# A change to a kernel

A Trainium2 kernel in raw Bass. Each change is traced through the code before it is run; then its result is given, and at the end why.

## The inputs

From the reference program:

~~~python
kernel_name = 'mk_flamingo_gated_d1_seqx_r2_0164e8'
~~~

The reference program's inputs, by name, type and shape:

~~~text
x: float32 [4, 2048, 512]
ctx_768: float32 [4, 77, 384]
g_xattn: float32 [1]
g_ffn: float32 [1]
L0_xattn_Wq: float32 [512, 1024]
L0_xattn_Wk: float32 [384, 1024]
L0_xattn_Wv: float32 [384, 1024]
L0_xattn_Wo: float32 [1024, 512]
L0_xattn_bo: float32 [512]
L0_ffn_W: float32 [8, 512, 512]
L0_ffn_b: float32 [8, 512]
L0_ffn_logits: float32 [8]
L0_ffn_u: float32 [8]
~~~

## The kernel

This version passes the check below. Parts that the changes do not touch are left out, as marked.

~~~python
from contextlib import ExitStack
import concourse.bass as bass
from concourse import mybir
ALU = mybir.AluOpType
ACT = mybir.ActivationFunctionType
AX = mybir.AxisListType
F32 = mybir.dt.float32
F16 = mybir.dt.float16
U32 = mybir.dt.uint32
P = 128
HEADS = 16
DH = 64
# ... lines 13 to 15 left out
PROB_BITS = 14
WF_BITS = 13
FLOOR = 1e-15
def flamingo_layer(nc, x, ctx_in, g_xattn, g_ffn, wq, wk, wv, wo, bo, ffn_w, ffn_b, logits, u, out):
    B, SQ, D = x.shape
    _, J, CD = ctx_in.shape
    ID = HEADS * DH
    HJ = HEADS * J
    NOPS = ffn_w.shape[0]
    KT = D // P
    CT = CD // P
    HP = ID // P
    BJ = B * J
    NQ = SQ // P
    NC = -(-HJ // P)
    PW = 2 * J
# ... lines 32 to 38 left out
    HB = 512 // J
    BANKS = [(h, min(h + HB, HEADS)) for h in range(0, HEADS, HB)]
# ... lines 41 to 44 left out
    with ExitStack() as stack:
        def sb(name, shape, dt=F32):
            return stack.enter_context(nc.sbuf_tensor(name, shape, dt))
        def sem(name):
            return stack.enter_context(nc.semaphore(name))
# ... lines 50 to 61 left out
        a_split = [folded(k) for k in range(KT)]
# ... lines 63 to 79 left out
        wv_raw = c.take(CT * ID).rearrange("p (k n) -> p k n", k=CT)
        ctx_raw = c.take(B * CD)[0:J, :].rearrange("p (b n) -> p b n", b=B)
        assert c.at <= SLOT_WORDS
        c.at = SLOT_WORDS
        wf_raw = c.take(KT * D).rearrange("p (k n) -> p k n", k=KT)
        c.at = 2 * SLOT_WORDS
        wk_raw = c.take(CT * ID).rearrange("p (k n) -> p k n", k=CT)
        ctxT = c.take(CT * BJ).rearrange("p (k n) -> p k n", k=CT)
        v_stage = [c.take(2 * BJ).rearrange("p (e n) -> p e n", e=2)]
        assert c.at <= 3 * SLOT_WORDS
        c.at = 3 * SLOT_WORDS
        wq_raw = c.take(KT * ID).rearrange("p (k n) -> p k n", k=KT)
        v_stage.append(c.take(2 * BJ).rearrange("p (e n) -> p e n", e=2))
        assert c.at <= 4 * SLOT_WORDS
# ... lines 94 to 99 left out
        c.at = 3 * D
        vT = c.take(HP * BJ).rearrange("p (h n) -> p h n", h=HP)
        assert c.at <= 8 * D
        c.at = 3 * D
        k_stage = c.take(2 * BJ).rearrange("p (e n) -> p e n", e=2)
        assert c.at <= 5 * D
        late = sb("late", [P, HP * D + HP * BJ])
        c = Carve(late)
        kT = c.take(HP * BJ).rearrange("p (h n) -> p h n", h=HP)
        wqT = c.take(HP * D).rearrange("p (h n) -> p h n", h=HP)
# ... lines 110 to 115 left out
        assert c.at <= HP * D + HP * BJ
        pT_last = fold_area[:, 0:KEYS // 2].bitcast(F16).rearrange("p (c n) -> p c n", n=P)
        ident = sb("ident", [P, P])
        pick_area = sb("pick_area", [P, 88])
        pick, pick_idx = pick_area[0:1, 0:80], pick_area[0:1, 80:88].bitcast(U32)
        cst = sb("cst", [P, 32])
# ... lines 122 to 129 stand in the diff
            return red[:, FROM[m] + n:FROM[m] + n + 1]
        def parts_of(m):
            return red[:, FROM[m]:FROM[m] + PARTS[m] + 1]
# ... lines 133 to 139 left out
        banks = stack.enter_context(nc.psum_tensor("banks", [P, 8, 512], F32))
        s_ps = [banks[:, 0:3, :], banks[:, 5:8, :]]
        o_ps, f_ps = banks[:, 3, :], banks[:, 4, :]
        ctx_loaded, wf_loaded, small_loaded, gates_loaded, bias_loaded, wf_reloaded = (
            sem("ctx_loaded"), sem("wf_loaded"), sem("small_loaded"), sem("gates_loaded"), sem("bias_loaded"), sem("wf_reloaded"))
        wv_loaded, wo_loaded, wq_loaded, wk_loaded = ([sem(f"{w}_loaded{n}") for n in range(2)] for w in ("wv", "wo", "wq", "wk"))
        ident_zero, ident_ready, floor_set, consts_set, pads_set = (
            sem("ident_zero"), sem("ident_ready"), sem("floor_set"), sem("consts_set"), sem("pads_set"))
        ctxT_done, ctxT_copied = sem("ctxT_done"), sem("ctxT_copied")
        v_done, v_copied, v_scaled, v_scaled_end = sem("v_done"), sem("v_copied"), sem("v_scaled"), sem("v_scaled_end")
        k_done, k_copied = sem("k_done"), sem("k_copied")
# ... lines 151 to 157 stand in the diff
        v_staged, v_stage_hi, v_stage_lo = sem("v_staged"), sem("v_stage_hi"), sem("v_stage_lo")
        k_staged, k_stage_hi, k_stage_lo = sem("k_staged"), sem("k_stage_hi"), sem("k_stage_lo")
        vw_turned = [sem(f"vw_turned{t}") for t in range(KT)]
        pick_step, idx_ready, gate_ready = sem("pick_step"), sem("idx_ready"), sem("gate_ready")
        exp_scale_ready, o_scale_ready, f_scale_ready, bias_ready = (
            sem("exp_scale_ready"), sem("o_scale_ready"), sem("f_scale_ready"), sem("bias_ready"))
        x_loaded = [sem(f"x_loaded{r}") for r in range(B)]
        turn_due = sem("turn_due")
        out_stored = [sem(f"out_stored{r}") for r in range(2)]
        x_stats, x_var, ve1_ready, x_rstd, xn_ready, res_ready = (
            sem("x_stats"), sem("x_var"), sem("ve1_ready"), sem("x_rstd"), sem("xn_ready"), sem("res_ready"))
        x_hi, x_lo, xT_turned = sem("x_hi"), sem("x_lo"), sem("xT_turned")
        s_done, mx_ready, shifted, exp_done = sem("s_done"), sem("mx_ready"), sem("shifted"), sem("exp_done")
        sum_ready, rsum_ready, p_ready, p_hi, p_lo, pT_turned, pad_zeroed = (
            sem("sum_ready"), sem("rsum_ready"), sem("p_ready"), sem("p_hi"), sem("p_lo"), sem("pT_turned"), sem("pad_zeroed"))
        p_tail, pT_parts = sem("p_tail"), [sem(f"pT_part{i}") for i in range(3)]
        o_done, x2_ready, x2_stats, x2_var, ve2_ready, x2_rstd, x2n_ready, x2b_ready = (
            sem("o_done"), sem("x2_ready"), sem("x2_stats"), sem("x2_var"), sem("ve2_ready"), sem("x2_rstd"), sem("x2n_ready"), sem("x2b_ready"))
        x2_hi, x2_lo, x2T_turned, x2T_high, f_done, out_ready = (
            sem("x2_hi"), sem("x2_lo"), sem("x2T_turned"), sem("x2T_high"), sem("f_done"), sem("out_ready"))
# ... lines 178 to 190 left out
        def is_first(q, b):
            return isinstance(q, int) and (q, b) == (0, 0)
# ... lines 193 to 195 left out
        EARLY = BANKS[1][1] * J // P
        def pieces_done(q, b, piece):
            return nth(q, b) + (1 if positive(q, b, 1) else 0) + pieces(q, b).index(piece) + 1
        def heads_of(piece):
            return BANKS[piece[0]][0], BANKS[piece[1] - 1][1]
# ... lines 201 to 206 left out
        def o_place(q, b):
            return banks[:, 0, :] if near_last(q, b, 1) else o_ps
        def f_place(q, b):
            return banks[:, 5, :] if near_last(q, b, 1) else f_ps
        def steps(eng, step):
# ... lines 212 to 214 left out
                for n in range(B):
                    step(*tile(q, FIRST % B, n))
# ... lines 217 to 243 stand in the diff
            return stage.rearrange("p e (b j) -> p e b j", b=B)
        def pair_of_heads(cols):
            return cols.rearrange("p b (e j) -> p e b j", e=2)
        def one_bank(first, e, start, stop):
            return banks[:, first + e, 0:BJ].rearrange("p (b j) -> p b j", b=B)[:, :, start:stop]
        LAST_LOWS = [(0, 0, BODY - (HP - 1) * PW, LOW), (0, BODY - (HP - 1) * PW, J, TAIL),
                     (1, 0, BODY + TH - (HJ - J), TAIL), (1, BODY + TH - (HJ - J), J, LOW + TAIL - TH)]
        def low(lo, value, scale, hi):
            return nc.vector.scalar_tensor_tensor(out=lo, in0=value, scalar=scale, in1=hi, op0=ALU.mult, op1=ALU.subtract)
        @block.sync
        def _(sp):
# ... lines 255 to 272 stand in the diff
            for r in range(2):
                sp.dma_start(xin[:, r, :], x[r, 0:P, :]).then_inc(x_loaded[r], 16)
# ... lines 275 to 277 left out
            def turn_x(q1, b1):
                due(x_lo, nth(q1, b1) + 1)
                if positive(q1, b1, 2):
                    due(s_done, nth(q1, b1, len(BANKS)) - len(BANKS))
# ... lines 282 to 286 left out
            def turn_values(t, start=0, stop=B):
# ... lines 288 to 290 left out
                sp.wait_ge(v_stage_lo, staged_before((t + 1) * HP))
                if t == 0:
                    sp.wait_ge(v_done, HP)
                    sp.wait_ge(ctxT_done, B)
                if t == 1:
                    sp.wait_ge(parts_ready[WF], 1)
                if t >= 2:
                    sp.wait_ge(v_stage_lo, staged_before(UNITS))
                    sp.wait_ge(k_done, HP)
                if t == 3:
                    sp.wait_ge(wqT_done, HP)
                    sp.wait_ge(parts_ready[WQ], 2)
# ... lines 303 to 311 left out
            sp.dma_start(bias[:, 0, :], bo.rearrange("(a n) -> a n", a=1).to_broadcast([P, D])).then_inc(bias_loaded, 16)
            sp.dma_start(bias[:, 1, :], ffn_b[bass.ds(op, 1), :].to_broadcast([P, D])).then_inc(bias_loaded, 16)
            sp.dma_start(wf_again, ffn_w[bass.ds(op, 1), :, :].rearrange("o (k p) n -> p (o k) n", p=P)).then_inc(wf_reloaded, 16)
            def step(q, b):
# ... lines 316 to 347 left out
                if valid(q):
# ... lines 349 to 362 left out
                    due(p_lo, pieces_done(q, b, last))
# ... lines 364 to 371 left out
        def _(pool):
            nc.gpsimd.memset(ident[:, :], 0.0).then_inc(ident_zero, 1)
            pool.wait_ge(ident_zero, 1)
            nc.gpsimd.affine_select(out=ident[:, :], in_=ident[:, :], compare_op=ALU.not_equal, fill=1.0, base=0,
                                    pattern=[[-1, P]], channel_multiplier=1).then_inc(ident_ready, 1)
            pool.dma_start(gate_in[:, 0:1], g_xattn.rearrange("(a n) -> a n", a=1).to_broadcast([P, 1])).then_inc(gates_loaded, 16)
            pool.dma_start(gate_in[:, 1:2], g_ffn.rearrange("(a n) -> a n", a=1).to_broadcast([P, 1])).then_inc(gates_loaded, 16)
# ... lines 379 to 389 left out
                    pool.wait_ge(out_ready, nth(q1, b1) - 3)
                nc.gpsimd.tensor_tensor(res[:, b1, :], xin[:, b1, :], bias[:, 0, :], ALU.add).then_inc(res_ready, 1)
# ... lines 392 to 398 stand in the diff
                nc.gpsimd.tensor_copy(hi, value).then_inc(v_stage_hi, 1)
# ... lines 400 to 406 stand in the diff
                if k < KT - 1:
                    pool.wait_ge(vw_turned[k], 16 * B)
                pool.wait_ge(k_staged, n + 1)
                nc.gpsimd.tensor_copy(hi, value).then_inc(k_stage_hi, 1)
                pool.wait_ge(k_stage_hi, n + 1)
# ... lines 412 to 421 stand in the diff
            def weights_low():
                pool.wait_ge(wf_hi, 1)
# ... lines 424 to 447 left out
                    pool.wait_ge(x2_lo if is_last(q2, b2) else x2n_ready, nth(q2, b2) + 1)
                    nc.gpsimd.tensor_tensor(res[:, b2, :], res[:, b2, :], bias[:, 1, :], ALU.add).then_inc(x2b_ready, 1)
# ... lines 450 to 455 stand in the diff
                               banks[:, b, 0:CT * J].rearrange("p (k n) -> p k n", k=CT)).then_inc(ctxT_copied, 1)
            act.wait_ge(small_loaded, 32)
# ... lines 458 to 463 left out
            nc.scalar.activation(pick[0:1, 48:56], pick[0:1, 40:48], ACT.Ln, scale=-1.0).then_inc(pick_step, 1)
            act.wait_ge(gates_loaded, 32)
            nc.scalar.activation(gates, gate_in, ACT.Tanh).then_inc(gate_ready, 1)
            def x_high(q1, b1):
                act.wait_ge(xn_ready, nth(q1, b1) + 1)
# ... lines 469 to 477 stand in the diff
            def copy_q(n):
# ... lines 479 to 485 stand in the diff
                u = t * HP + h
                act.wait_ge(vwT_done, 2 * (u + 1))
                if staged(u):
                    n = staged_before(u)
                    if n >= 2:
                        act.wait_ge(v_stage_lo, n - 1)
                    nc.scalar.copy(v_stage[n % 2], banks[:, value_bank(u):value_bank(u) + 2, 0:BJ]).then_inc(v_staged, 1)
                else:
                    nc.scalar.copy(pair_of_heads(slots[t][:, :, h * PW:(h + 1) * PW]), pair_banks(value_bank(u))).then_inc(vwT_hi, 1)
            for t in range(KT):
# ... lines 496 to 505 stand in the diff
                if k < KT - 1:
                    act.wait_ge(vw_turned[k], 16 * B)
# ... lines 508 to 525 stand in the diff
            def step(q, b):
                q1, b1 = tile(q, b, 1)
                q2, b2 = tile(q, b, -2)
                if valid(q2):
# ... lines 530 to 532 left out
                    nc.scalar.activation(x2s[:, 0, :], x2n, ACT.Copy, scale=2.0 ** XN_BITS).then_inc(x2_hi, 1)
                first = is_first(q, b)
# ... lines 535 to 538 left out
                if valid(q):
                    exponentials(q, b, 1)
                    exponentials(q, b, 2)
                    *_, last = pieces(q, b)
                    for piece in pieces(q, b):
                        probs_high(q, b, piece)
                    act.wait_ge(p_hi, pieces_done(q, b, last))
                    nc.scalar.copy(ps.rearrange("p (s n) -> p s n", s=2)[:, :, HJ:HJ + TH],
                                   ps[:, BODY:HJ].rearrange("p (s n) -> p s n", s=2)).then_inc(p_tail, 1)
                if first:
                    act.wait_ge(bias_loaded, 32)
                    act.wait_ge(gate_ready, 1)
                    for k in range(2):
                        nc.scalar.activation(bias[:, k, :], bias[:, k, :], ACT.Copy, scale=gates[:, k:k + 1]).then_inc(bias_ready, 1)
                if isinstance(q, int) and (q, b) == (0, 1):
                    act.wait_ge(wf_reloaded, 16)
                    act.wait_ge(scale_f_ready, 1)
                    nc.scalar.activation(wf_again, wf_again, ACT.Copy, scale=scale_f).then_inc(wf_scaled, 1)
                    act.wait_ge(wf_scaled, 1)
                    nc.scalar.copy(wf_split[:, 0, :, :], wf_again).then_inc(wf_hi, 1)
            NB = len(BANKS)
            def exponentials(q, b, k):
                cols = slice(BANKS[k][0] * J, BANKS[k][1] * J)
                act.wait_ge(shifted, nth(q, b, NB) + k + 1)
                nc.scalar.activation(probs[:, cols], probs[:, cols], ACT.Exp, scale=exp_scale).then_inc(exp_done, 1)
            def probs_high(q, b, piece):
                h0, h1 = heads_of(piece)
# ... lines 566 to 573 left out
                nc.scalar.activation(ps[:, h0 * J:h1 * J], probs[:, h0 * J:h1 * J], ACT.Copy,
                                     scale=2.0 ** PROB_BITS).then_inc(p_hi, 1)
            steps(act, step)
        @block.vector
        def _(dve):
# ... lines 579 to 591 left out
            def part(m, n, data):
                return nc.vector.tensor_reduce(part_of(m, n), data, AX.XY, ALU.max, apply_absolute_value=True).then_inc(parts_ready[m], 1)
            def largest(m):
                dve.wait_ge(parts_ready[m], PARTS[m])
                nc.vector.reduce_max(amax[:, m:m + 1], parts_of(m), AX.X).then_inc(amax_ready[m], 1)
            def power_of_two(m, bank, at=0):
                dve.wait_ge(amax_spread[m], 1)
                nc.vector.reduce_max(top[:, m:m + 1], banks[:, bank, at:at + P], AX.X).then_inc(pow_step[m], 1)
                dve.wait_ge(pow_step[m], 1)
                nc.vector.tensor_scalar(pow2[:, m:m + 1].bitcast(U32), top[:, m:m + 1].bitcast(U32), 0x7F800000, None,
                                        ALU.bitwise_and).then_inc(pow_step[m], 1)
                dve.wait_ge(pow_step[m], 2)
                nc.vector.reciprocal(rcp[:, m:m + 1], pow2[:, m:m + 1]).then_inc(pow_step[m], 1)
# ... lines 605 to 609 left out
            def x_normalized(q1, b1):
                dve.wait_ge(x_rstd, nth(q1, b1) + 1)
                nc.vector.tensor_scalar(xn, xin[:, b1, :], mv1[:, 0:1], rstd1, ALU.subtract, ALU.mult).then_inc(xn_ready, 1)
            def x_low(q1, b1):
                dve.wait_ge(x_hi, nth(q1, b1) + 1)
# ... lines 615 to 621 stand in the diff
            dve.wait_ge(floor_set, 1)
            value_part(0)
            for n in range(2):
                dve.wait_ge(wo_loaded[n], 16)
                part(WO, n, wo_raw[:, n * HP // 2:(n + 1) * HP // 2, :])
# ... lines 627 to 645 stand in the diff
                if staged(u):
                    return
                first = value_bank(u)
                dve.wait_ge(vwT_hi, highs_after(u))
                if h < HP - 1:
                    cols = slice(h * PW, (h + 1) * PW)
                    nc.vector.tensor_tensor(pair_of_heads(slots[t][:, :, LOW + h * PW:LOW + (h + 1) * PW]), pair_banks(first),
                                            pair_of_heads(slots[t][:, :, cols]), ALU.subtract).then_inc(vwT_lo, 1)
# ... lines 654 to 657 left out
                                                slots[t][:, :, key + start:key + stop], ALU.subtract).then_inc(vwT_lo, 1)
            for t in range(KT):
# ... lines 660 to 703 stand in the diff
                    if v == 2:
                        x_low(0, 0)
                        x_moments(0, 1)
                    if v == 3:
                        dve.wait_ge(x_stats, 2)
# ... lines 709 to 715 stand in the diff
                                           in1=pow2[:, WQ:WQ + 1], op0=ALU.mult, op1=ALU.mult).then_inc(exp_scale_ready, 1)
            nc.vector.scalar_tensor_tensor(out=back_o, in0=pow2[:, VV:VV + 1], scalar=back * 2.0 ** -PROB_BITS,
                                           in1=pow2[:, WO:WO + 1], op0=ALU.mult, op1=ALU.mult).then_inc(o_scale_ready, 1)
            dve.wait_ge(gate_ready, 1)
            nc.vector.scalar_tensor_tensor(out=f_scale, in0=pow2[:, WF:WF + 1], scalar=2.0 ** (-WF_BITS - XN_BITS),
                                           in1=gates[:, 1:2], op0=ALU.mult, op1=ALU.mult).then_inc(f_scale_ready, 1)
            dve.wait_ge(o_scale_ready, 1)
            nc.vector.tensor_tensor(o_scale, back_o, gates[:, 0:1], ALU.mult).then_inc(o_scale_ready, 1)
            NB = len(BANKS)
            def by_head(ap):
                return ap.rearrange("p (h n) -> p h n", n=J)
            def step(q, b):
# ... lines 728 to 731 left out
                def maxima(k):
                    h0, h1 = BANKS[k]
                    dve.wait_ge(s_done, nth(q, b, NB) + k + 1)
                    nc.vector.reduce_max(mx[:, h0:h1], by_head(s_ps[b % 2][:, k, 0:(h1 - h0) * J]), AX.X).then_inc(mx_ready, 1)
                def shift(k):
                    h0, h1 = BANKS[k]
                    dve.wait_ge(mx_ready, nth(q, b, NB) + k + 1)
                    nc.vector.tensor_tensor(by_head(probs[:, h0 * J:h1 * J]), by_head(s_ps[b % 2][:, k, 0:(h1 - h0) * J]),
                                            mx[:, h0:h1].unsqueeze(2).to_broadcast([P, h1 - h0, J]), ALU.subtract).then_inc(shifted, 1)
                def softmax(piece):
                    h0, h1 = heads_of(piece)
                    there = pieces_done(q, b, piece)
                    values, factors = by_head(probs[:, h0 * J:h1 * J]), rsum[:, h0:h1]
                    dve.wait_ge(exp_done, nth(q, b, NB) + piece[1])
                    nc.vector.reduce_sum(sums[:, h0:h1], values, AX.X).then_inc(sum_ready, 1)
                    dve.wait_ge(sum_ready, there)
                    nc.vector.reciprocal(factors, sums[:, h0:h1]).then_inc(rsum_ready, 1)
                    dve.wait_ge(rsum_ready, there)
                    nc.vector.tensor_tensor(values, values, factors.unsqueeze(2).to_broadcast([P, h1 - h0, J]),
                                            ALU.mult).then_inc(p_ready, 1)
                def probs_low(piece):
                    h0, h1 = heads_of(piece)
                    dve.wait_ge(p_hi, pieces_done(q, b, piece))
                    low(ps[:, LOW + h0 * J:LOW + h1 * J], probs[:, h0 * J:h1 * J], 2.0 ** PROB_BITS,
                        ps[:, h0 * J:h1 * J]).then_inc(p_lo, 1)
                def output(q3=q3, b3=b3):
# ... lines 758 to 763 left out
                    nc.vector.scalar_tensor_tensor(out=outb[:, b3 % 2, :], in0=f_place(q3, b3), scalar=f_scale, in1=res[:, b3, :],
                                                   op0=ALU.mult, op1=ALU.add).then_inc(out_ready, 1)
                def attention_sum():
# ... lines 767 to 770 left out
                    nc.vector.scalar_tensor_tensor(out=res[:, bp, :], in0=o_place(qp, bp), scalar=o_scale, in1=res[:, bp, :],
                                                   op0=ALU.mult, op1=ALU.add).then_inc(x2_ready, 1)
# ... lines 773 to 791 left out
                if valid(q2):
                    dve.wait_ge(x2_rstd, nth(q2, b2) + 1)
                    nc.vector.tensor_scalar(x2n, res[:, b2, :], mv2[:, 0:1], rstd2, ALU.subtract, ALU.mult).then_inc(x2n_ready, 1)
# ... lines 795 to 808 left out
                if valid(q):
                    *early, last = pieces(q, b)
                    for piece in early:
                        softmax(piece)
                    softmax(last)
# ... lines 814 to 828 left out
        def _(pe):
            def split_products(ps, lhs, rhs, first, last):
# ... lines 831 to 836 stand in the diff
                for k in range(CT):
                    mm = nc.tensor.transpose(banks[:, b, k * J:(k + 1) * J], ctx_raw[:, b, k * P:(k + 1) * P], ident[0:J, 0:J])
                mm.then_inc(ctxT_done, 1)
            pe.wait_ge(ctxT_copied, B)
# ... lines 841 to 867 stand in the diff
            def query_turned(n):
                if n == 0:
                    for half in range(2):
                        pe.wait_ge(wq_loaded[half], 16)
                for h in (2 * n, 2 * n + 1):
                    for k in range(KT):
                        mm = nc.tensor.transpose(banks[:, query_bank(n) + h % 2, k * P:(k + 1) * P],
                                                 wq_raw[:, k, h * P:(h + 1) * P], ident[:, :])
                    mm.then_inc(wqT_done, 1)
            def value_bank_free(u):
                if staged(u):
# ... lines 879 to 895 stand in the diff
                    nc.tensor.matmul(banks[:, first + e, 0:BJ], weights[rows, h, t * P:(t + 1) * P], data[rows, h, :],
                                     start=True, stop=True).then_inc(done, 1)
# ... lines 898 to 953 stand in the diff
                    mm.then_inc(s_done, 1)
            def attention(q, b):
                *early, last = pieces(q, b)
                turned = probs_place(q, b)
                turns = 16 if not positive(q, b, 1) else 32
                if early:
                    for s in range(2):
                        pe.wait_ge(pT_parts[s], turns)
                else:
                    pe.wait_ge(pT_turned, nth(q, b, 16) + 16)
                if positive(q, b, 1):
# ... lines 965 to 971 stand in the diff
                    if early and ch == EARLY:
                        pe.wait_ge(pT_parts[2], turns)
# ... lines 974 to 979 left out
            def ffn(q, b):
# ... lines 981 to 986 left out
                elif not near_last(q, b, 1):
                    pe.wait_ge(out_ready, nth(q, b) - (1 if is_last(q, b) else 0))
                turned, place = x2_place(q, b), f_place(q, b)
                if is_last(q, b):
                    for k in range(KT):
                        for r in range(2):
                            nc.tensor.matmul(place, turned[:, 0, k, :], wf_split[:, r, k, :], start=k == 0 and r == 0, stop=False)
                    pe.wait_ge(x2T_turned, nth(q, b, 16) + 16)
                    for k in range(KT):
                        mm = nc.tensor.matmul(place, turned[:, 1, k, :], wf_split[:, 0, k, :], start=False, stop=k == KT - 1)
                else:
                    for k in range(KT):
                        mm = split_products(place, lambda s: turned[:, s, k, :], lambda s: wf_split[:, s, k, :], k == 0, k == KT - 1)
# ... lines 1000 to 1032 left out
~~~

## The check

Each version is built for the chip and then run in the instruction-level simulator with its race detector on. The run must end, and the outputs must be finite and agree with the reference within bounds. A version can fail by a data race, a semaphore race, a deadlock, NaN or inf, wrong values, a read of memory that it has not written, or a refusal by the build. The simulator fills memory that was never written with NaN and refuses most reads of bytes that still belong to an earlier tile.

## Change 1, to the kernel above

~~~diff
--- before.py
+++ after.py
@@ -122,8 +122,8 @@
         stats = sb("stats", [P, 64])
         red = sb("red", [P, 64])
         VV, WO, KK, WQ, WF = range(5)
-        FROM = [0, 5, 8, 13, 16]
-        PARTS = [4, 2, 4, 2, 1]
+        FROM = [0, 6, 9, 14, 17]
+        PARTS = [5, 2, 4, 2, 1]
         amax, top, pow2, rcp = red[:, 20:25], red[:, 25:30], red[:, 30:35], red[:, 35:40]
         scale_v, scale_q, scale_f, back_o = red[:, 40:41], red[:, 41:42], red[:, 42:43], red[:, 43:44]
         def part_of(m, n):
@@ -151,7 +151,7 @@
         parts_ready, amax_ready, amax_spread, pow_step = (
             [sem(f"{w}{m}") for m in range(5)] for w in ("parts_ready", "amax_ready", "amax_spread", "pow_step"))
         scale_v_ready, scale_q_ready, scale_f_ready = sem("scale_v_ready"), sem("scale_q_ready"), sem("scale_f_ready")
-        wqT_done, wqT_copied, k_scaled = sem("wqT_done"), sem("wqT_copied"), sem("k_scaled")
+        wqT_done, wqT_copied, k_scaled = sem("wqT_done"), sem("wqT_copied"), [sem(f"k_scaled{n}") for n in range(2)]
         wf_scaled, wf_hi, wf_lo = sem("wf_scaled"), sem("wf_hi"), sem("wf_lo")
         a_done, a_hi, a_lo = sem("a_done"), sem("a_hi"), sem("a_lo")
         vwT_done, vwT_hi, vwT_tail, vwT_lo = sem("vwT_done"), sem("vwT_hi"), sem("vwT_tail"), sem("vwT_lo")
@@ -217,27 +217,45 @@
             for n in range(FIRST + LOOPS * B, NT + 3):
                 step(*tile(0, 0, n))
         UNITS = KT * HP
-        V_BANKS = [0, 4, 2]
-        A_BANKS = [6, 0, 4, 2]
+        ROUND = [0, 4, 6, 2]
         LOWS = 4
+        SPREAD_AT = 512 - P
         STAGED_EACH = 5
-        Q_AFTER = [9, 14, 19, 23]
-        K_AFTER = Q_AFTER[:3]
-        K_ORDER = [*range(KT - 2), KT - 1, KT - 2]
+        VISITS = [7, 12, 17, 22]
+        V_GROUPS = [(0, 2), (2, 4), (4, 6), (6, 7), (7, 8)]
+        K_ORDER = [KT - 1, *range(KT - 1)]
+        def value_place(u):
+            return u + 2 * sum(u > w for w in VISITS)
+        def query_place(n):
+            return value_place(VISITS[n]) + 1
+        def project_place(n):
+            return query_place(n) + 1
+        def key_place(v):
+            return UNITS + 2 * len(VISITS) + v
+        def pair_at(place):
+            return ROUND[place % len(ROUND)]
+        def value_bank(u):
+            return pair_at(value_place(u))
+        def key_bank(v):
+            return pair_at(key_place(v))
+        def query_bank(n):
+            return pair_at(query_place(n))
         def k_bank(h):
-            return 2 + h if h < 2 else 6 + h % 2
+            return 2 + h if h < 2 else pair_at(project_place(h // 2 - 1)) + h % 2
         def staged(u):
-            return u % STAGED_EACH == STAGED_EACH - 1
+            return u % STAGED_EACH == 4
         def staged_before(u):
             return u // STAGED_EACH
-        def value_bank(u):
-            return V_BANKS[(u + sum(u > w for w in Q_AFTER)) % 3]
-        def query_bank(n):
-            return V_BANKS[(Q_AFTER[n] + 1 + n) % 3]
         def highs_after(u):
             return u + 1 - staged_before(u + 1)
         def lows_after(u):
             return highs_after(u) + (u + 1) // HP * (LOWS - 1)
+        def key_staged(v):
+            return v % STAGED_EACH == 3
+        def key_staged_before(v):
+            return (v + 1) // STAGED_EACH
+        def key_highs_after(v):
+            return v + 1 - key_staged_before(v + 1)
         def pair_banks(first):
             return banks[:, first:first + 2, 0:BJ].rearrange("p e (b j) -> p e b j", b=B)
         def pair_of_stage(stage):
@@ -255,18 +273,16 @@
             sp.dma_start(ctx_raw, ctx_in.rearrange("b j d -> j b d")).then_inc(ctx_loaded, 16)
             sp.dma_start(pick[0:1, 0:NOPS], logits.rearrange("(a n) -> a n", a=1)).then_inc(small_loaded, 16)
             sp.dma_start(pick[0:1, 8:8 + NOPS], u.rearrange("(a n) -> a n", a=1)).then_inc(small_loaded, 16)
-            for n in range(2):
-                cols = slice(n * ID // 2, (n + 1) * ID // 2)
-                sp.dma_start(wv_raw[:, :, cols], wv.rearrange("(k p) n -> p k n", p=P)[:, :, cols]).then_inc(wv_loaded[n], 16)
+            sp.dma_start(wv_raw[:, :, ID // 2:ID], wv.rearrange("(k p) n -> p k n", p=P)[:, :, ID // 2:ID]).then_inc(wv_loaded[1], 16)
             for n in range(2):
                 rows = slice(n * HP // 2, (n + 1) * HP // 2)
                 sp.dma_start(wo_raw[:, rows, :], wo.rearrange("(h p) n -> p h n", p=P)[:, rows, :]).then_inc(wo_loaded[n], 16)
+            for n in range(2):
+                cols = slice(n * ID // 2, (n + 1) * ID // 2)
+                sp.dma_start(wk_raw[:, :, cols], wk.rearrange("(k p) n -> p k n", p=P)[:, :, cols]).then_inc(wk_loaded[n], 16)
             sp.wait_ge(idx_ready, 1)
             op = sp.value_load(pick_idx[0:1, 0:1], min_val=0, max_val=NOPS - 1)
             sp.dma_start(wf_raw, ffn_w[bass.ds(op, 1), :, :].rearrange("o (k p) n -> p (o k) n", p=P)).then_inc(wf_loaded, 16)
-            for n in range(2):
-                cols = slice(n * ID // 2, (n + 1) * ID // 2)
-                sp.dma_start(wk_raw[:, :, cols], wk.rearrange("(k p) n -> p k n", p=P)[:, :, cols]).then_inc(wk_loaded[n], 16)
             for n in range(2):
                 rows = slice(n * KT // 2, (n + 1) * KT // 2)
                 sp.dma_start(wq_raw[:, rows, :], wq.rearrange("(k p) n -> p k n", p=P)[:, rows, :]).then_inc(wq_loaded[n], 16)
@@ -392,7 +408,7 @@
             for t in range(KT):
                 nc.gpsimd.memset(slots[t].rearrange("p b (s n) -> p (b s) n", s=2)[:, :, BODY + TAIL + TH:LOW], 0.0).then_inc(pads_set, 1)
             def staged_value(n):
-                t, h = divmod((n + 1) * STAGED_EACH - 1, HP)
+                t, h = divmod(n * STAGED_EACH + 4, HP)
                 value = pair_of_stage(v_stage[n % 2])
                 hi, lo = (pair_of_heads(slots[t][:, :, at + h * PW:at + (h + 1) * PW]) for at in (0, LOW))
                 pool.wait_ge(v_staged, n + 1)
@@ -400,7 +416,7 @@
                 pool.wait_ge(v_stage_hi, n + 1)
                 nc.gpsimd.tensor_tensor(lo, value, hi, ALU.subtract).then_inc(v_stage_lo, 1)
             def staged_key(n):
-                turn, h = divmod((n + 1) * STAGED_EACH - 1, HP)
+                turn, h = divmod(n * STAGED_EACH + 3, HP)
                 k = K_ORDER[turn]
                 value = pair_of_stage(k_stage)
                 hi, lo = (pair_of_heads(a_split[k][:, s, :, h * PW:(h + 1) * PW]) for s in range(2))
@@ -412,10 +428,10 @@
                 nc.gpsimd.tensor_tensor(lo, value, hi, ALU.subtract).then_inc(k_stage_lo, 1)
             for n in range(staged_before(UNITS)):
                 staged_value(n)
-                if n == 3:
+                if n == 4:
                     x_scale(0, 0)
             x_scale(0, 1)
-            for n in range(staged_before(UNITS)):
+            for n in range(key_staged_before(UNITS)):
                 staged_key(n)
             pool.wait_ge(a_done, 2 * UNITS)
             nc.gpsimd.memset(ps.rearrange("p (s n) -> p s n", s=2)[:, :, BODY + TAIL + TH:LOW], 0.0).then_inc(pad_zeroed, 1)
@@ -450,6 +466,7 @@
             steps(pool, step)
         @block.scalar
         def _(act):
+            act.dma_start(wv_raw[:, :, 0:ID // 2], wv.rearrange("(k p) n -> p k n", p=P)[:, :, 0:ID // 2]).then_inc(wv_loaded[0], 16)
             for b in range(B):
                 act.wait_ge(ctxT_done, b + 1)
                 nc.scalar.copy(ctxT[:, :, b * J:(b + 1) * J],
@@ -469,9 +486,9 @@
                 if positive(q1, b1, 1):
                     act.wait_ge(xT_turned, nth(q1, b1, 16))
                 nc.scalar.activation(xs[:, 0, :], xn, ACT.Copy, scale=2.0 ** XN_BITS).then_inc(x_hi, 1)
-            for h in range(0, HP, 2):
-                act.wait_ge(v_done, h + 2)
-                nc.scalar.copy(vT[:, h:h + 2, :], banks[:, h:h + 2, 0:BJ]).then_inc(v_copied, 1)
+            for h0, h1 in V_GROUPS:
+                act.wait_ge(v_done, h1)
+                nc.scalar.copy(vT[:, h0:h1, :], banks[:, h0:h1, 0:BJ]).then_inc(v_copied, 1)
             def copy_k(h):
                 act.wait_ge(k_done, h + 2)
                 nc.scalar.copy(kT[:, h:h + 2, :], banks[:, k_bank(h):k_bank(h) + 2, 0:BJ]).then_inc(k_copied, 1)
@@ -479,7 +496,7 @@
                 act.wait_ge(wqT_done, 2 * n + 2)
                 nc.scalar.copy(wqT[:, 2 * n:2 * n + 2, :], banks[:, query_bank(n):query_bank(n) + 2, :]).then_inc(wqT_copied, 1)
             act.wait_ge(scale_v_ready, 1)
-            act.wait_ge(v_copied, HP // 2)
+            act.wait_ge(v_copied, len(V_GROUPS))
             nc.scalar.activation(vT[:, 5:HP, :], vT[:, 5:HP, :], ACT.Copy, scale=scale_v).then_inc(v_scaled_end, 1)
             copy_k(0)
             def value_high(t, h):
@@ -496,10 +513,14 @@
                 for h in range(HP):
                     value_high(t, h)
                     u = t * HP + h
-                    if u in Q_AFTER:
-                        copy_q(Q_AFTER.index(u))
-                    if u in K_AFTER:
-                        copy_k(2 * K_AFTER.index(u) + 2)
+                    if u in VISITS:
+                        n = VISITS.index(u)
+                        copy_q(n)
+                        if n < len(VISITS) - 1:
+                            copy_k(2 * n + 2)
+                    if u == VISITS[3] + 3:
+                        act.wait_ge(scale_q_ready, 1)
+                        nc.scalar.activation(kT[:, 0:HP // 2, :], kT[:, 0:HP // 2, :], ACT.Copy, scale=scale_q).then_inc(k_scaled[0], 1)
                 act.wait_ge(vwT_hi, highs_after((t + 1) * HP - 1))
                 nc.scalar.copy(slots[t][:, :, LOW + BODY:LOW + BODY + TAIL], slots[t][:, :, BODY:HJ]).then_inc(vwT_tail, 1)
             for turn, k in enumerate(K_ORDER):
@@ -508,18 +529,18 @@
                 for h in range(HP):
                     v = turn * HP + h
                     act.wait_ge(a_done, 2 * (v + 1))
-                    if staged(v):
-                        n = staged_before(v)
+                    if key_staged(v):
+                        n = key_staged_before(v)
                         if n:
                             act.wait_ge(k_stage_lo, n)
-                        nc.scalar.copy(k_stage, banks[:, A_BANKS[v % 4]:A_BANKS[v % 4] + 2, 0:BJ]).then_inc(k_staged, 1)
+                        nc.scalar.copy(k_stage, banks[:, key_bank(v):key_bank(v) + 2, 0:BJ]).then_inc(k_staged, 1)
                     else:
-                        nc.scalar.copy(pair_of_heads(a_split[k][:, 0, :, h * PW:(h + 1) * PW]), pair_banks(A_BANKS[v % 4])).then_inc(a_hi, 1)
+                        nc.scalar.copy(pair_of_heads(a_split[k][:, 0, :, h * PW:(h + 1) * PW]), pair_banks(key_bank(v))).then_inc(a_hi, 1)
                     if v == 1:
                         x_high(0, 0)
-                    if v == 15:
+                    if v == 20:
                         x_high(0, 1)
-            act.wait_ge(k_stage_lo, staged_before(UNITS))
+            act.wait_ge(k_stage_lo, key_staged_before(UNITS))
             for r in range(2, B):
                 act.dma_start(xin[:, r, :], x[r, 0:P, :]).then_inc(x_loaded[r], 16)
             act.wait_ge(exp_scale_ready, 1)
@@ -615,7 +636,7 @@
                 low(xs[:, 1, :], xn, 2.0 ** XN_BITS, xs[:, 0, :]).then_inc(x_lo, 1)
             def value_part(n):
                 dve.wait_ge(v_copied, n + 1)
-                part(VV, n, vT[:, 2 * n:2 * n + 2, :])
+                part(VV, n, vT[:, V_GROUPS[n][0]:V_GROUPS[n][1], :])
             def key_part(n):
                 dve.wait_ge(k_copied, n + 1)
                 part(KK, n, kT[:, 2 * n:2 * n + 2, :])
@@ -627,19 +648,17 @@
             largest(WO)
             value_part(1)
             value_part(2)
-            dve.wait_ge(wf_loaded, 16)
-            part(WF, 0, wf_raw)
-            largest(WF)
+            power_of_two(WO, 0)
             value_part(3)
+            value_part(4)
             largest(VV)
-            power_of_two(WO, 0)
             power_of_two(VV, 4)
             dve.wait_ge(pow_step[WO], 3)
             dve.wait_ge(pow_step[VV], 3)
             nc.vector.scalar_tensor_tensor(out=scale_v, in0=rcp[:, VV:VV + 1], scalar=2.0 ** FOLD_BITS, in1=rcp[:, WO:WO + 1],
                                            op0=ALU.mult, op1=ALU.mult).then_inc(scale_v_ready, 1)
             dve.wait_ge(scale_v_ready, 1)
-            for h0, h1 in ((0, 2), (2, 5)):
+            for h0, h1 in ((0, 1), (1, 2), (2, 5)):
                 nc.vector.tensor_scalar(vT[:, h0:h1, :], vT[:, h0:h1, :], scale_v, None, ALU.mult).then_inc(v_scaled, 1)
             def value_low(t, h):
                 u = t * HP + h
@@ -660,44 +679,48 @@
                 for h in range(HP):
                     value_low(t, h)
                     u = t * HP + h
-                    if u in K_AFTER[:2]:
-                        n = K_AFTER.index(u)
-                        dve.wait_ge(wq_loaded[n], 16)
-                        part(WQ, n, wq_raw[:, n * KT // 2:(n + 1) * KT // 2, :])
+                    if u == VISITS[0]:
+                        dve.wait_ge(wf_loaded, 16)
+                        part(WF, 0, wf_raw)
+                        largest(WF)
+                        key_part(0)
+                    if u in VISITS[1:3]:
+                        n = VISITS.index(u)
+                        dve.wait_ge(wq_loaded[n - 1], 16)
+                        part(WQ, n - 1, wq_raw[:, (n - 1) * KT // 2:n * KT // 2, :])
                         key_part(n)
-                    if u == K_AFTER[2]:
+                    if u == VISITS[2]:
                         largest(WQ)
-                        key_part(2)
+                        dve.wait_ge(k_copied, 3)
+                        power_of_two(WF, k_bank(4), SPREAD_AT)
+                        dve.wait_ge(pow_step[WF], 3)
+                        nc.vector.tensor_scalar(scale_f, rcp[:, WF:WF + 1], 2.0 ** WF_BITS, None, ALU.mult).then_inc(scale_f_ready, 1)
+                    if u == VISITS[2] + 2:
+                        key_part(3)
+                        largest(KK)
+                    if u == VISITS[3]:
                         x_moments(0, 0)
                         dve.wait_ge(x_stats, 1)
                         x_variance()
-                    if u == K_AFTER[2] + 2:
-                        key_part(3)
-                        largest(KK)
-                    if u == Q_AFTER[3] + 1:
-                        power_of_two(KK, 6)
-                        power_of_two(WQ, 7)
+                    if u == VISITS[3] + 1:
+                        power_of_two(KK, pair_at(project_place(3)))
+                        power_of_two(WQ, pair_at(project_place(3)) + 1)
                         dve.wait_ge(pow_step[KK], 3)
                         dve.wait_ge(pow_step[WQ], 3)
                         nc.vector.scalar_tensor_tensor(out=scale_q, in0=rcp[:, KK:KK + 1], scalar=2.0 ** FOLD_BITS, in1=rcp[:, WQ:WQ + 1],
                                                        op0=ALU.mult, op1=ALU.mult).then_inc(scale_q_ready, 1)
                         dve.wait_ge(scale_q_ready, 1)
-                    if u in (Q_AFTER[3] + 2, Q_AFTER[3] + 4):
-                        h0 = 0 if u == Q_AFTER[3] + 2 else HP // 2
-                        nc.vector.tensor_scalar(kT[:, h0:h0 + HP // 2, :], kT[:, h0:h0 + HP // 2, :], scale_q, None, ALU.mult).then_inc(k_scaled, 1)
-                    if u == Q_AFTER[3] + 6:
-                        power_of_two(WF, 6, P)
-                        dve.wait_ge(pow_step[WF], 3)
-                        nc.vector.tensor_scalar(scale_f, rcp[:, WF:WF + 1], 2.0 ** WF_BITS, None, ALU.mult).then_inc(scale_f_ready, 1)
+                    if u == VISITS[3] + 4:
+                        nc.vector.tensor_scalar(kT[:, HP // 2:HP, :], kT[:, HP // 2:HP, :], scale_q, None, ALU.mult).then_inc(k_scaled[1], 1)
             for turn, k in enumerate(K_ORDER):
                 if k < KT - 1:
                     dve.wait_ge(vw_turned[k], 16 * B)
                 for h in range(HP):
                     v = turn * HP + h
                     cols = slice(h * PW, (h + 1) * PW)
-                    if not staged(v):
-                        dve.wait_ge(a_hi, highs_after(v))
-                        nc.vector.tensor_tensor(pair_of_heads(a_split[k][:, 1, :, cols]), pair_banks(A_BANKS[v % 4]),
+                    if not key_staged(v):
+                        dve.wait_ge(a_hi, key_highs_after(v))
+                        nc.vector.tensor_tensor(pair_of_heads(a_split[k][:, 1, :, cols]), pair_banks(key_bank(v)),
                                                 pair_of_heads(a_split[k][:, 0, :, cols]), ALU.subtract).then_inc(a_lo, 1)
                     if v == 0:
                         x_normalized(0, 0)
@@ -709,7 +732,7 @@
                         x_variance()
                     if v == 6:
                         x_normalized(0, 1)
-                    if v == 17:
+                    if v == 22:
                         x_low(0, 1)
             back = 2.0 ** -FOLD_BITS
             nc.vector.scalar_tensor_tensor(out=exp_scale, in0=pow2[:, KK:KK + 1], scalar=back * 2.0 ** -XN_BITS * DH ** -0.5,
@@ -831,6 +854,9 @@
                 for n, (l, r) in enumerate(((0, 0), (0, 1), (1, 0))):
                     mm = nc.tensor.matmul(ps, lhs(l), rhs(r), start=first and n == 0, stop=last and n == 2)
                 return mm
+            def spread(m, bank, at=0):
+                pe.wait_ge(amax_ready[m], 1)
+                nc.tensor.transpose(banks[:, bank, at:at + P], amax[:, m:m + 1].to_broadcast([P, P]), ident[:, :]).then_inc(amax_spread[m], 1)
             pe.wait_ge(ident_ready, 1)
             pe.wait_ge(ctx_loaded, 16)
             for b in range(B):
@@ -841,27 +867,21 @@
             for h in range(HP):
                 if h % (HP // 2) == 0:
                     pe.wait_ge(wv_loaded[h // (HP // 2)], 16)
+                if h == HP - 1:
+                    pe.wait_ge(v_copied, 1)
+                    spread(WO, 0)
                 for k in range(CT):
                     mm = nc.tensor.matmul(banks[:, h, 0:BJ], wv_raw[:, k, h * P:(h + 1) * P], ctxT[:, k, :],
                                           start=k == 0, stop=k == CT - 1)
                 mm.then_inc(v_done, 1)
-            def spread(m, bank, at=0):
-                pe.wait_ge(amax_ready[m], 1)
-                nc.tensor.transpose(banks[:, bank, at:at + P], amax[:, m:m + 1].to_broadcast([P, P]), ident[:, :]).then_inc(amax_spread[m], 1)
             def keys_of(h):
                 if h % (HP // 2) == 0:
                     pe.wait_ge(wk_loaded[h // (HP // 2)], 16)
-                if h == 2:
-                    pe.wait_ge(v_copied, HP // 2)
-                if h >= 4 and h % 2 == 0:
-                    pe.wait_ge(k_copied, h // 2)
                 for k in range(CT):
                     mm = nc.tensor.matmul(banks[:, k_bank(h), 0:BJ], wk_raw[:, k, h * P:(h + 1) * P], ctxT[:, k, :],
                                           start=k == 0, stop=k == CT - 1)
                 mm.then_inc(k_done, 1)
-            pe.wait_ge(v_copied, 2)
-            spread(WO, 0)
-            pe.wait_ge(parts_ready[VV], 2)
+            pe.wait_ge(v_copied, 3)
             keys_of(0)
             spread(VV, 4)
             keys_of(1)
@@ -879,17 +899,32 @@
                     pe.wait_ge(v_staged, staged_before(u) + 1)
                 else:
                     pe.wait_ge(vwT_lo, lows_after(u))
-            def before_free(place):
-                turns = [w + 1 + n for n, w in enumerate(Q_AFTER)]
-                if place in turns:
-                    pe.wait_ge(wqT_copied, turns.index(place) + 1)
+            def query_bank_free(n):
+                pe.wait_ge(wqT_copied, n + 1)
+            def project_bank_free(n):
+                if n < len(VISITS) - 1:
+                    pe.wait_ge(k_copied, n + 2)
+                    if n == 1:
+                        pe.wait_ge(pow_step[WF], 1)
                 else:
-                    value_bank_free(place - sum(turn < place for turn in turns))
+                    pe.wait_ge(pow_step[KK], 1)
+                    pe.wait_ge(pow_step[WQ], 1)
             def key_bank_free(v):
-                if staged(v):
-                    pe.wait_ge(k_staged, staged_before(v) + 1)
+                if key_staged(v):
+                    pe.wait_ge(k_staged, key_staged_before(v) + 1)
                 else:
-                    pe.wait_ge(a_lo, highs_after(v))
+                    pe.wait_ge(a_lo, key_highs_after(v))
+            def taken_before(place):
+                last = place - len(ROUND)
+                for n in range(len(VISITS)):
+                    if last == query_place(n):
+                        return query_bank_free(n)
+                    if last == project_place(n):
+                        return project_bank_free(n)
+                if last >= key_place(0):
+                    key_bank_free(last - key_place(0))
+                elif last >= 0:
+                    value_bank_free(last - 2 * sum(last > project_place(n) for n in range(len(VISITS))))
             def unit(first, weights, data, t, h, done):
                 for e in range(2):
                     rows = slice(DH * e, DH * e + DH)
@@ -898,56 +933,59 @@
             for t in range(KT):
                 for h in range(HP):
                     u = t * HP + h
-                    place = u + sum(u > w for w in Q_AFTER)
-                    if place >= 3:
-                        before_free(place - 3)
+                    taken_before(value_place(u))
+                    if u < 3:
+                        pe.wait_ge(v_scaled, u + 1)
                     if u == 0:
-                        pe.wait_ge(v_scaled, 1)
+                        pe.wait_ge(pow_step[WO], 1)
+                    if u == 1:
                         pe.wait_ge(pow_step[VV], 1)
-                    if u == 1:
-                        pe.wait_ge(pow_step[WO], 1)
-                    if u == 2:
-                        pe.wait_ge(v_scaled, 2)
+                    if u == 3:
                         pe.wait_ge(k_copied, 1)
                     if u == 5:
                         pe.wait_ge(v_scaled_end, 1)
                     unit(value_bank(u), wo_raw, vT, t, h, vwT_done)
-                    if u in Q_AFTER:
-                        n = Q_AFTER.index(u)
-                        before_free(place - 2)
+                    if u in VISITS:
+                        n = VISITS.index(u)
+                        taken_before(query_place(n))
                         query_turned(n)
-                        if u in K_AFTER:
+                        taken_before(project_place(n))
+                        if n < len(VISITS) - 1:
+                            if n == 1:
+                                spread(WF, k_bank(2 * n + 2), SPREAD_AT)
                             keys_of(2 * n + 2)
                             keys_of(2 * n + 3)
                         else:
-                            pe.wait_ge(k_copied, HP // 2)
-                            spread(WF, 6, P)
-                            spread(KK, 6)
-                            spread(WQ, 7)
-            pe.wait_ge(pow_step[KK], 1)
-            pe.wait_ge(pow_step[WQ], 1)
-            pe.wait_ge(pow_step[WF], 1)
+                            spread(KK, pair_at(project_place(n)))
+                            spread(WQ, pair_at(project_place(n)) + 1)
+            pe.wait_ge(k_copied, HP // 2)
             pe.wait_ge(wqT_copied, HP // 2)
             for turn, k in enumerate(K_ORDER):
                 for h in range(HP):
                     v = turn * HP + h
                     if v in (0, HP // 2):
-                        pe.wait_ge(k_scaled, 1 + v // (HP // 2))
-                    if 0 < v < 4:
-                        value_bank_free(UNITS - 4 + v)
-                    if v >= 4:
-                        key_bank_free(v - 4)
-                    unit(A_BANKS[v % 4], wqT, kT, k, h, a_done)
-            def keys_folded():
-                pe.wait_ge(a_lo, highs_after(UNITS - 1))
-                pe.wait_ge(k_stage_lo, staged_before(UNITS))
+                        pe.wait_ge(k_scaled[v // (HP // 2)], 1)
+                    taken_before(key_place(v))
+                    unit(key_bank(v), wqT, kT, k, h, a_done)
+            LAST_TURN = UNITS - HP
+            def keys_folded(n):
+                taken = max(v for v in range(UNITS) if key_bank(v) == n // 2 * 2)
+                needed = LAST_TURN + -(-BANKS[n][1] // 2) - 1
+                pe.wait_ge(a_lo, key_highs_after(max(taken, needed)))
+                pe.wait_ge(k_stage_lo, key_staged_before(needed + 1))
+                pe.wait_ge(k_staged, key_staged_before(max(taken, needed) + 1))
+            def all_folded():
+                pe.wait_ge(a_lo, key_highs_after(UNITS - 1))
+                pe.wait_ge(k_stage_lo, key_staged_before(UNITS))
             def scores(q, b):
                 pe.wait_ge(xT_turned, nth(q, b, 16) + 16)
                 for n, (h0, h1) in enumerate(BANKS):
                     if positive(q, b, 2):
                         pe.wait_ge(shifted, nth(q, b, len(BANKS)) + n + 1 - 2 * len(BANKS))
+                    elif is_first(q, b):
+                        keys_folded(n)
                     else:
-                        keys_folded()
+                        all_folded()
                     for k in range(KT):
                         mm = split_products(s_ps[b % 2][:, n, 0:(h1 - h0) * J], lambda s: xT[:, b % 2, s, k, :],
                                             lambda s: a_split[k][:, s, b, h0 * J:h1 * J], k == 0, k == KT - 1)
@@ -965,7 +1003,7 @@
                     if not near_last(q, b, 1):
                         pe.wait_ge(x2_ready, nth(q, b) - (1 if is_last(q, b) else 0))
                 else:
-                    keys_folded()
+                    all_folded()
                     for t in range(KT):
                         pe.wait_ge(vw_turned[t], 16 * B)
                 for ch in range(NC - 1):
~~~

### Trace

1. Hunks in order.
- `FROM`/`PARTS`: VV gets five parts; column offsets in `red` move.
- `k_scaled` becomes two semaphores.
- Bank plan: `ROUND = [0, 4, 6, 2]`, `VISITS = [7, 12, 17, 22]`, `V_GROUPS`, `K_ORDER`, place functions, `key_staged` helpers.
- SP: first half of `wv` leaves the queue; `wk` loads move ahead of the `idx_ready` wait.
- Pool: staging indices, `x_scale(0, 0)` after n == 4, key count through `key_staged_before`.
- ACT: starts the `wv` half load, copies `vT` by group, runs copy_q/copy_k at visits, scales the lower half of `kT`, and uses the new key banks.
- DVE: five value parts, earlier `power_of_two(WO, 0)`, three `v_scaled` steps, WF work moved to visits 0 and 2, KK/WQ to visit 3.
- PE: `spread` defined earlier, WO spread before value h = 7, `taken_before` for bank reuse from place 4 on, WF spread at visit 1, per-bank `keys_folded(n)`.

2. Sizes. `copy_q` fills `wqT` rows of D words from whole 512-word banks, so D = 512, KT = 4, HP = 8, UNITS = 32. B and J stand in omitted lines or inputs; the steps below do not need them except where stated.

3. Columns of `red`. Each m takes PARTS + 1 columns: 0-5, 6-8, 9-13, 14-16, 17-18. `amax` begins at 20, so there is no overlap. The code behind `floor_set` is left out, so whether it covers the moved floor columns cannot be read.

4. Loads. Could PE read `wv_raw` before the ACT-queue load lands? `pe.wait_ge(wv_loaded[h // (HP // 2)], 16)` covers h = 0 and h = 4 with separate semaphores. The Trainium skill's DMA page says that only the full 16 means the data has landed, and that is what is awaited. `wk_raw` is likewise gated by `wk_loaded[n]`.

5. WO spread. Before h = 7, PE waits `v_copied >= 1` (heads 0 and 1 out of banks 0, 1) and then `amax_ready[WO]`. DVE needs `floor_set`, `value_part(0)`, with v_copied 1 from v_done 2, and the `wo` loads. PE has already completed h = 0..6, so no cycle forms. DVE then does parts 1 and 2 (v_done 6), `power_of_two(WO, 0)`, part 3 (v_done 7) and part 4 (v_done 8, which follows the spread in PE's order).

6. VV spread and first keys. `v_copied >= 3` frees banks 0-5; `keys_of(0)` and `keys_of(1)` write banks 2, 3 and the spread writes bank 4. Unit 0 writes banks 0, 1 after `v_scaled >= 1` and `pow_step[WO] >= 1`. Unit 1 writes 4, 5 after `pow_step[VV] >= 1`. Unit 2 writes 6, 7: nothing names `v_copied` 5 there, but `v_scaled >= 3` follows `scale_v_ready`, which follows `value_part(4)`. Unit 3 writes 2, 3 after `k_copied >= 1`. Heads 0, 1 and 2-4 of `vT` match the three `v_scaled` increments, and `v_scaled_end` gates h = 5.

7. The places, computed by hand with `value_place(u) = u + 2 * (visits below u)`:
- u = 0..7: places 0..7; query 0 at 8, project 0 at 9.
- u = 8..12: places 10..14; query 1 at 15, project 1 at 16.
- u = 13..17: places 17..21; query 2 at 22, project 2 at 23.
- u = 18..22: places 24..28; query 3 at 29, project 3 at 30.
- u = 23..31: places 31..39; keys from 40.

8. First round of `taken_before`. Place 4 (u = 4): last = 0, waits vwT_lo >= 1. Place 7: last = 3, waits 4. Query 0, place 8: last = 4, a staged unit, waits v_staged >= 1. Project 0, place 9: last = 5, lows_after(5) = 6 - 1 = 5. u = 9, place 11: last = 7, lows_after(7) = 8 - 1 + 3 = 10, equal to six ordinary lows plus four for h = 7. u = 10 waits wqT_copied 1; u = 11 waits k_copied 2. All are produced by work on earlier units.

9. Visit 1 (u = 12). Query 1: last = 11, unit 9, staged, v_staged >= 2. Project 1: last = 12, unit 10, lows 9 + 3 = 12. Then `spread(WF, k_bank(4), 384)` writes bank 0 at columns 384-511. Its `amax_ready[WF]` comes from `largest(WF)` at DVE's u == 7, after `wf_loaded`; DVE can reach that point. Keys 4 and 5 fill banks 0 and 1 from column 0; an overlap would need BJ > 384, and the inputs give BJ = 4 * 77 = 308. `copy_k(4)` on ACT yields k_copied 3.

10. Who reads that spread, and who waits for it? The next user of pair 0 is place 20. `value_place(16) = 16 + 2 * 2 = 20`, so it is unit 16. `taken_before(20)` has last = 16 = `project_place(1)` and calls `project_bank_free(1)`, which issues `pe.wait_ge(k_copied, 3)` and, for n == 1, `pe.wait_ge(pow_step[WF], 1)`. PE therefore stops before unit 16 until DVE's first step of `power_of_two(WF, ...)`.

11. Where does DVE run that? Only under `if u == VISITS[2]:`, which is u == 17, after `value_low(t, h)` for u = 17. `staged(17)` is 17 % 5 = 2, false, so `value_low` reaches `dve.wait_ge(vwT_hi, highs_after(17))`. highs_after(17) = 18 - staged_before(18) = 18 - 3 = 15, which counts the high of unit 17 itself. ACT's `value_high` for u = 17 first does `act.wait_ge(vwT_done, 2 * (u + 1))`, that is 36.

12. Could vwT_done reach 36? Each unit adds 2. PE is held before unit 16, so it stands at 32. Even DVE's `value_low` for u = 16 would need vwT_hi 17 - 3 = 14, one more than the 13 highs of u = 0..15. Hence PE waits on `pow_step[WF]`, DVE waits on `vwT_hi`, and ACT waits on `vwT_done`, which only PE raises.

13. Is there another source of `pow_step[WF]`? Its increments stand in `power_of_two(m, ...)`, and the only call with WF is the one under u == 17; the old call at `Q_AFTER[3] + 6` is removed. The cycle involves no timing: each queue is in order and every run reaches it. A different visit could escape only if the reuse fell later than unit 17, and the four-pair round puts it at unit 16.

14. Remaining places, briefly. KK and WQ spreads sit at place 30 (banks 6, 7), after PE's u = 22; DVE reads them at u == 23, and the reuse is place 34, u = 26. That has three units of room and no cycle. WQ parts come at u = 12 and 17 and `largest(WQ)` at 17, before the spread. Key turn 0 now writes `a_split[3]` without a `vw_turned` wait; the memory of `folded(3)` is in omitted lines, and that point is beyond the stop. `keys_folded(n)` is beyond it as well.

15. Weighing. The early bank handovers close by named waits. The cycle of steps 10 to 13 is certain on every schedule and precedes the unresolved alias and the score waits. The forecast is that PE, ACT and DVE stop around unit 16 and the kernel never ends.

Verdict before the run: it deadlocks (chance of passing: 3 in 100).

### Result

The version deadlocked.

~~~text
DeadlockException: Deadlock detected!
simulate(): machine quiescent with 62 timeline(s) still parked — deadlock:
  core 0 I-102: parked on SemWait { wait: SyncWait { sync_type: semaphore, id: 162, ant_name: Some("vwT_tail"), wait_mode: sem_ge_imm, wait_value: Some(3), wait_reg: None }, receive_overhead_ns: 0 }
  core 0 I-1525: parked on SemWait { wait: SyncWait { sync_type: semaphore, id: 161, ant_name: Some("vwT_hi"), wait_mode: sem_ge_imm, wait_value: Some(14), wait_reg: None }, receive_overhead_ns: 7 }
  core 0 I-2588: parked on SemWait { wait: SyncWait { sync_type: semaphore, id: 146, ant_name: Some("pow_step4"), wait_mode: sem_ge_imm, wait_value: Some(1), wait_reg: None }, receive_overhead_ns: 29 }
[cut]
~~~

## Trying a fix

Steps 10 to 13 found this: `pow_step4` at 1 is the wait of `project_bank_free(1)` before unit 16, `vwT_hi` at 14 is `value_low` of unit 16. The message is cut. The WF reading must precede unit 16 on DVE; moving it keeps the bank guard.

~~~diff
--- before.py
+++ after.py
@@ -692,4 +692,5 @@
                     if u == VISITS[2]:
                         largest(WQ)
+                    if u == VISITS[1] + 2:
                         dve.wait_ge(k_copied, 3)
                         power_of_two(WF, k_bank(4), SPREAD_AT)
~~~

DVE now reads the WF spread at u == 14. It then needs highs only through unit 13 and `k_copied` 3, which follow work PE issues before unit 16, so the cycle opens. `project_bank_free(1)` still guards the bank. The remaining risk is what the stop hid: `a_split[3]` written first, likely over older data, the moved floor columns, and the per-bank `keys_folded(n)`. The printed counts for the later places agree, so a pass is more likely than not. Chance of passing: 77 in 100.

The patched version passed the check.

The run confirms that the stop at unit 16 is gone; the patched version was not run on a chip. The patch cures the fault and keeps the wait, the spread's place and `largest(WQ)` at `VISITS[2]`. DVE now first waits for `k_copied` 3 at u == 14 instead of u == 17. The forecast's `a_split[3]` risk rested on left-out lines. The per-bank `keys_folded(n)` passed only with the rest, so it is not proven alone.

## Why change 1 failed

The rule comes from the code: a step awaited before a bank's reuse must not lie behind work that needs the unit that reuses it, or a later unit. Before the change, the WF spread sat in bank 6, which is outside `V_BANKS`, and PE awaited `pow_step[WF]` after all value units, so DVE could read it late. A chip would hang as well, since each engine's own wait keeps it from the increment that the next one needs.

The trace in hindsight. The forecast of a deadlock was right. Steps 10 to 13 decided it and hold: they place the wait before unit 16 and its only producer behind unit 17. The last sentence of step 13 holds only while DVE reads the spread at u == 17; the patch leaves the reuse at unit 16 and moves the reading instead.

The pass of the patched version shows, for the simulator and these inputs only, that none of the points which the trace left open makes the check fail: the floor columns of step 3, and the `a_split[3]` memory and `keys_folded(n)` of step 14. The patch touches none of those lines. D = 512 in step 2 is inferred from `copy_q`.

To carry over. When a change puts a wait for a side result before a bank's reuse, work out which unit reuses the bank and check that the engine producing that result does so before any wait that needs that unit or a later one, directly or through another engine.
